# A change to a kernel

A Trainium2 kernel in raw Bass. Each change is traced through the code before it is run; then its result is given, and at the end why.

## The inputs

From the reference program:

~~~python
kernel_name = 'mk_gnn_preln_d1_gnn_r8_5683ff'
_drawn_inputs = setup_inputs
def setup_inputs(seed: int=0):
    np.random.seed(seed)
    _w = jnp.asarray
    def _rec_inputs():
        import jax
        import jax.numpy as jnp
        _gk = jax.random.key(seed)
        x = -8.776e-05 + 1 * jax.random.normal(jax.random.fold_in(_gk, 1), (1250, 512), jnp.float32)
        src = jax.random.randint(jax.random.fold_in(_gk, 2), (40000,), 0, 1250, jnp.int32)
        dst = jnp.minimum((1250 * jax.random.uniform(jax.random.fold_in(_gk, 3), (40000,)) ** 2.0).astype(jnp.int32), 9999)
        _o = jnp.argsort(dst, stable=True)
        src = src[_o]
        dst = dst[_o]
        return (x, src, dst)
    x, src, dst = _rec_inputs()
    def _L0_gnn_setup():
        import jax, jax.numpy as jnp
        import numpy as np
        N_NODES = 1250
        N_EDGES = 20000
        D_FEAT = 512
        OUT_CH = 512
        key = jax.random.key(seed)
        k1, k2, k3, k4 = jax.random.split(key, 4)
        x = jax.random.normal(k1, (N_NODES, D_FEAT), dtype=jnp.float32)
        edge_index = jax.random.randint(k2, (N_EDGES, 2), 0, N_NODES, dtype=jnp.int64)
        W = jax.random.normal(k3, (OUT_CH, 2 * D_FEAT), dtype=jnp.float32) / np.sqrt(2 * D_FEAT)
        b = jax.random.normal(k4, (OUT_CH,), dtype=jnp.float32) * 0.01
        return {'x': x, 'edge_index': edge_index, 'num_local_nodes': N_NODES, 'W': W, 'b': b}
    _L0_gnn_all = _L0_gnn_setup()
    _L0_gnn_in = {k: v for k, v in _L0_gnn_all.items() if k in ('W', 'b')}
    del _L0_gnn_all
    return {'x': x, 'src': src, 'dst': dst, 'L0_gnn_W': _L0_gnn_in['W'], 'L0_gnn_b': _L0_gnn_in['b']}
def setup_inputs(seed=0):
    import zlib
    import numpy as np
    out = dict(_drawn_inputs(seed))
    spreads = {}
    factors = {'L0_gnn_b': 4.142}
    for name, (base, spread) in spreads.items():
        noise = np.random.default_rng([zlib.crc32(name.encode()), seed]).standard_normal(out[name].shape)
        drawn = base * np.exp(spread * noise) if base else spread * noise
        out[name] = jnp.asarray(drawn.astype(out[name].dtype))
    for name, factor in factors.items():
        out[name] = (out[name] * factor).astype(out[name].dtype)
    return out
~~~

## The kernel

This version passes the check below.

~~~python
from contextlib import ExitStack
import concourse.bass as bass
from concourse import mybir
ALU = mybir.AluOpType
ACT = mybir.ActivationFunctionType
F32 = mybir.dt.float32
F16 = mybir.dt.float16
F32R = mybir.dt.float32r
I32 = mybir.dt.int32
P = 128
EPS = 1e-5
GROUP = 2
def bass_gnn_edge_messages(nc, x, src, dst, wt, bias, out):
    N, D = x.shape
    (E,) = src.shape
    KC = D // P
    NB = -(-N // P)
    LAST = N - (NB - 1) * P
    EP = max(p for p in range(1, P + 1) if E % p == 0)
    EC = E // EP
    GS = GROUP * P
    NG = (E + NB * (GS - 1)) // GS
    NT = NG * GROUP
    assert NT <= 512 and EC % NB == 0 and D == 512
    B = 8
    BATCHES = EC // B
    RB = 5
    EARLY = 2
    PAIRS = (NB - EARLY) // 2
    BPT = BATCHES // PAIRS
    FIRST = BPT // 4 * 2
    RG = 6
    RM = 4
    WG = 2
    T = 12
    TURNS = NG // T
    GATHER_AHEAD = 2
    EVEN_LAG = 2
    ODD_LAG = 1
    SPLIT_LAG = 2
    SUM_LAG = 3
    ADD_LAG = 4
    assert GROUP == 2 and T % RG == 0 and T % RM == 0 and RG % WG == 0 and NG % WG == 0 and 2 * RM <= 2 * KC
    assert (NB - EARLY) % 2 == 0 and BATCHES % PAIRS == 0 and BPT % RB == 0
    v_rows = nc.dram_tensor("v_rows", [N, D], F32, kind="Internal").ap()
    with ExitStack() as ctx:
        def sb(name, shape, dt):
            return ctx.enter_context(nc.sbuf_tensor(name, shape, dt))
        def sem(name):
            return ctx.enter_context(nc.semaphore(name))
        bank = [ctx.enter_context(nc.psum_tensor(f"bank{i}", [P, 512], F32)) for i in range(8)]
        acc = sb("acc", [P, NB, D], F32)
        w_sb = sb("w_sb", [P, 2 * KC, D], F32)
        b_sb = sb("b_sb", [P, D], F32)
        iota1 = sb("iota1", [P, P], F32)
        iota16 = sb("iota16", [P, NT], F16)
        pcol = sb("pcol", [P, 1], F32)
        ident = sb("ident", [P, P], F32)
        earlier = sb("earlier", [P, P], F32)
        ones = sb("ones", [P, EC], F32)
        zeros = sb("zeros", [EP, P], F16)
        iota_b = sb("iota_b", [P, P, B], F16)
        group_no = sb("group_no", [P, NG], F32)
        eps_col = sb("eps_col", [P, 1], F32)
        src_i = sb("src_i", [EP, EC], I32)
        dst_i = sb("dst_i", [EP, EC], I32)
        tmp_i = sb("tmp_i", [EP, EC], I32)
        blk_i = sb("blk_i", [EP, EC], I32)
        blk_f = sb("blk_f", [EP, EC], F32)
        node1 = sb("node1", [EP, EC], F32)
        dst_h = sb("dst_h", [EP, EC], F16)
        cnt = sb("cnt", [EP, NB], F32)
        pos = sb("pos", [EP, EC], F32)
        pos_i = sb("pos_i", [EP, EC], I32)
        pos_lo = sb("pos_lo", [EP, EC], F16)
        pos_hi = sb("pos_hi", [EP, EC], F32)
        tot_i = sb("tot_i", [P, NB], I32)
        ngr_i = sb("ngr_i", [P, NB], I32)
        ngr = sb("ngr", [P, NB], F32)
        g_end = sb("g_end", [P, NB], F32)
        g_start = sb("g_start", [P, NB], F32)
        off = sb("off", [P, NB], F32)
        gb_f = sb("gb_f", [P, NG], F32)
        gb_i = sb("gb_i", [1, NG], I32)
        end_i = sb("end_i", [1, NB], I32)
        stats = sb("stats", [P, NB, 6], F32)
        mv = sb("mv", [P, NB, 2], F32)
        std = sb("std", [P, NB], F32)
        rstd = sb("rstd", [P, NB], F32)
        nmr = sb("nmr", [P, NB], F32)
        h = sb("h", [P, 2, D], F32)
        hT = sb("hT", [P, 2, D], F32)
        v_out = sb("v_out", [P, 2, D], F32)
        u_f = sb("u_f", [P, 2, D], F32)
        u2 = sb("u2", [P, 2, NB, D], F32R)
        hot_lo = sb("hot_lo", [EP, RB, P, B], F16)
        hot_lo_d = sb("hot_lo_d", [EP, RB, P, B], F16)
        hot_lo_s = sb("hot_lo_s", [EP, RB, B, P], F16)
        slot_dst = sb("slot_dst", [P, NT], I32)
        slot_node1 = sb("slot_node1", [P, NT], F32)
        window = sb("window", [P, RG * GROUP], I32)
        ident_r = sb("ident_r", [P, P], F32R)
        hot = sb("hot", [P, RG, GROUP, P], F32R)
        hotT = sb("hotT", [P, 2, GROUP, P], F32R)
        ring = sb("ring", [P, max(RG * GROUP * D * 4, RB * B * NT * 2, 2 * NB * EC * 4) // 4], F32)
        v_t = ring[:, 0:RG * GROUP * D].rearrange("p (r t d) -> p r t d", t=GROUP, d=D)
        msg_high = sb("msg_high", [P, RM, D], F32R)
        msg_low = sb("msg_low", [P, RM, D], F32R)
        pre, msg = w_sb[:, 0:RM, :], w_sb[:, RM:2 * RM, :]
        flat = ring[0:EP, :]
        in_blk, running = (flat[:, n * NB * EC:(n + 1) * NB * EC].rearrange("p (b c) -> p b c", b=NB)
                           for n in range(2))
        hot_hi = flat.bitcast(F16)[:, 0:RB * B * NT].rearrange("p (m c t) -> p m c t", m=RB, c=B)
        place_d, place_s = bank[0], bank[1]
        ps_hT, ps_cnt = bank[2], bank[3]
        ps_u, ps_v = bank[4:6], bank[6:8]
        ps_spread = bank[0:4]
        ps_hotT = [bank[i] for i in (4, 5)]
        ps_agg = [bank[i] for i in (6, 7)]
        src_in, dst_in, b_in = sem("src_in"), sem("dst_in"), sem("b_in")
        w_in = [sem(f"w_in{i}") for i in range(2)]
        x_in = [sem(f"x_in{i}") for i in range(2)]
        rest_zero = sem("rest_zero")
        first_consts, consts = sem("first_consts"), sem("consts")
        masks = sem("masks")
        dve_step = sem("dve_step")
        counted, summed = sem("counted"), sem("summed")
        mv_ready, std_ready, norm_ready = sem("mv_ready"), sem("std_ready"), sem("norm_ready")
        h_ready, hT_done, hT_ready = sem("h_ready"), sem("hT_done"), sem("hT_ready")
        u_done, v_done = sem("u_done"), sem("v_done")
        u_biased, u_high, u_low = sem("u_biased"), sem("u_high"), sem("u_low")
        v_copied = sem("v_copied")
        v_stored = [sem(f"v_stored{i}") for i in range(2)]
        room = sem("room")
        lo_ready, operands_d, operands_s = sem("lo_ready"), sem("operands_d"), sem("operands_s")
        dst_table, nodes_ready, groups_ready = sem("dst_table"), sem("nodes_ready"), sem("groups_ready")
        window_ready = sem("window_ready")
        v_landed = [[sem(f"v_landed{r}_{t}") for t in range(GROUP)] for r in range(RG)]
        hot_ready, hotT_done, hotT_ready = sem("hot_ready"), sem("hotT_done"), sem("hotT_ready")
        spread = [sem(f"spread{t}") for t in range(GROUP)]
        u_placed, pre_ready = sem("u_placed"), sem("pre_ready")
        msg_ready = [sem(f"msg_ready{t}") for t in range(GROUP)]
        split_ready = sem("split_ready")
        gathers_let = sem("gathers_let")
        summed_groups, added = sem("summed_groups"), sem("added")
        out_stored = sem("out_stored")
        def nth(i, j):
            return i * T + j
        def nth_in_place(i, j):
            return i * (T // RG) + j // RG + 1
        def exists(i, j):
            return not isinstance(i, int) or 0 <= nth(i, j) < NG
        def at_least(i, j, n):
            return not isinstance(i, int) or nth(i, j) >= n
        def turns(eng, step, steps):
            for j in range(T):
                step(0, j)
            with eng.Fori(1, TURNS) as i:
                for j in range(T):
                    step(i, j)
            for k in range(TURNS * T, steps):
                step(k // T, k % T)
        def is_block(g):
            return not isinstance(g, int) or g < NB
        def prepare_turns(eng, block_work, batch, ahead=False, between=None):
            def turn(o):
                for par in range(2):
                    own = range(FIRST) if par == 0 else range(FIRST, BPT)
                    if ahead:
                        block_work(o * 2 + EARLY + par, par, o)
                    for m in own:
                        batch(o * BPT + m, m % RB)
                        if m == own[1] and not ahead:
                            block_work(o * 2 + EARLY + par, par, o)
            with eng.Fori(0, PAIRS - 1) as o:
                turn(o)
            if between is not None:
                between()
            turn(PAIRS - 1)
        block = ctx.enter_context(nc.Block())
        @block.sync
        def _(sp):
            sp.dma_start(acc[:, 0:EARLY, :], x[0:EARLY * P, :].rearrange("(b p) d -> p b d", p=P)).then_inc(x_in[0], 16)
            sp.dma_start(src_i[:], src.rearrange("(p c) -> p c", p=EP)).then_inc(src_in, 16)
            for part in range(2):
                sp.dma_start(w_sb[:, part * KC:(part + 1) * KC, :],
                             wt[part * D:(part + 1) * D, :].rearrange("(c p) o -> p c o", p=P)).then_inc(w_in[part], 16)
            sp.dma_start(acc[:, EARLY:NB - 1, :],
                         x[EARLY * P:(NB - 1) * P, :].rearrange("(b p) d -> p b d", p=P)).then_inc(x_in[1], 16)
            sp.wait_ge(rest_zero, 1)
            sp.dma_start(acc[0:LAST, NB - 1, :], x[(NB - 1) * P:N, :]).then_inc(x_in[1], 16)
            sp.dma_start(dst_i[:], dst.rearrange("(p c) -> p c", p=EP)).then_inc(dst_in, 16)
            sp.dma_start(b_sb[:], bias.rearrange("(a d) -> a d", a=1).to_broadcast([P, D])).then_inc(b_in, 16)
            for g in range(NB):
                rows = P if g < NB - 1 else LAST
                sp.wait_ge(v_copied, g + 1)
                sp.dma_start(v_rows[g * P:g * P + rows, :], v_out[0:rows, g % 2, :]).then_inc(v_stored[g % 2], 16)
            sp.wait_ge(groups_ready, 2)
            for g in range(NB - 1):
                end = sp.value_load(end_i[0:1, g:g + 1], min_val=1, max_val=NG)
                sp.wait_ge(added, end)
                sp.dma_start(out[g * P:(g + 1) * P, :], acc[:, g, :]).then_inc(out_stored, 16)
            sp.wait_ge(added, NG)
            sp.dma_start(out[(NB - 1) * P:N, :], acc[0:LAST, NB - 1, :]).then_inc(out_stored, 16)
            sp.wait_ge(out_stored, 16 * NB)
        @block.gpsimd
        def _(pool):
            nc.gpsimd.iota(iota1[:], pattern=[[1, P]], base=1, channel_multiplier=0,
                           allow_small_or_imprecise_dtypes=True).then_inc(first_consts, 1)
            nc.gpsimd.iota(pcol[:], pattern=[[1, 1]], base=1, channel_multiplier=1,
                           allow_small_or_imprecise_dtypes=True).then_inc(first_consts, 1)
            nc.gpsimd.memset(acc[:, NB - 1, :], 0.0).then_inc(rest_zero, 1)
            nc.gpsimd.memset(zeros[:], 0.0).then_inc(consts, 1)
            nc.gpsimd.iota(iota16[:], pattern=[[1, NT]], base=0, channel_multiplier=0,
                           allow_small_or_imprecise_dtypes=True).then_inc(consts, 1)
            nc.gpsimd.iota(iota_b[:], pattern=[[1, P], [0, B]], base=0, channel_multiplier=0,
                           allow_small_or_imprecise_dtypes=True).then_inc(consts, 1)
            nc.gpsimd.iota(group_no[:], pattern=[[1, NG]], base=0, channel_multiplier=0,
                           allow_small_or_imprecise_dtypes=True).then_inc(consts, 1)
            for g in range(NB):
                pool.wait_ge(u_high, g + 1)
                nc.gpsimd.tensor_tensor(u2[:, 1, g, :], u_f[:, g % 2, :], u2[:, 0, g, :],
                                        ALU.subtract).then_inc(u_low, 1)
            for par in range(2):
                pool.wait_ge(v_stored[par], 16 * ((NB + 1 - par) // 2))
            pool.wait_ge(window_ready, 1)
            def gather(j, t, **add):
                r = j % RG
                nc.gpsimd.indirect_dma_start(
                    out=v_t[:, r, t, :], out_offset=None, in_=v_rows,
                    in_offset=bass.IndirectOffsetOnAxis(ap=window[:, r * GROUP + t:r * GROUP + t + 1], axis=0),
                    **add).then_inc(v_landed[r][t], 16)
            for j in range(GATHER_AHEAD):
                gather(j, 1)
            def step(i, j):
                pool.wait_ge(u_placed, nth(i, j) + 1)
                pool.sem_inc(gathers_let, 1)
                gather(j, 0, compute_op=ALU.add)
                if exists(i, j + GATHER_AHEAD):
                    if at_least(i, j + GATHER_AHEAD, RG):
                        pool.wait_ge(pre_ready, nth(i, j + GATHER_AHEAD - RG) + 1)
                        pool.sem_inc(gathers_let, 1)
                    gather(j + GATHER_AHEAD, 1)
            turns(pool, step, NG)
        @block.vector
        def _(dve):
            chain = [0]
            def link(ins):
                chain[0] += 1
                ins.then_inc(dve_step, 1)
                dve.wait_ge(dve_step, chain[0])
            def statistics(first, last, part):
                dve.wait_ge(x_in[part], 16 if part == 0 else 32)
                for b in range(first, last):
                    rows = P if b < NB - 1 else LAST
                    ins = nc.vector.bn_stats(stats[0:rows, b, :], acc[0:rows, b, :])
                link(ins)
                for b in range(first, last):
                    rows = P if b < NB - 1 else LAST
                    ins = nc.vector.bn_aggr(mv[0:rows, b, :], stats[0:rows, b, :])
                ins.then_inc(mv_ready, 1)
            def norms(first, last, part):
                dve.wait_ge(std_ready, part + 1)
                link(nc.vector.reciprocal(rstd[:, first:last], std[:, first:last]))
                nc.vector.scalar_tensor_tensor(nmr[:, first:last], mv[:, first:last, 0], -1.0, rstd[:, first:last],
                                               ALU.mult, ALU.mult).then_inc(norm_ready, 1)
            def bias_u(g, par, o):
                dve.wait_ge(u_done, g + 1)
                if o is not None:
                    dve.wait_ge(u_low, g - 1)
                nc.vector.tensor_tensor(u_f[:, par, :], ps_u[par][:], b_sb[:], ALU.add).then_inc(u_biased, 1)
            nc.vector.memset(ones[:], 1.0)
            nc.vector.memset(eps_col[:], EPS)
            nc.vector.memset(mv[:, NB - 1, :], 0.0)
            dve.wait_ge(first_consts, 2)
            nc.vector.tensor_scalar(ident[:], iota1[:], pcol[:], None, ALU.is_equal)
            nc.vector.tensor_scalar(earlier[:], iota1[:], pcol[:], None, ALU.is_gt).then_inc(masks, 1)
            nc.vector.tensor_scalar(ident_r[:], iota1[:], pcol[:], None, ALU.is_equal)
            statistics(0, EARLY, 0)
            dve.wait_ge(src_in, 16)
            nc.vector.tensor_scalar(blk_i[:], src_i[:], 7, None, ALU.arith_shift_right)
            link(nc.vector.tensor_scalar(tmp_i[:], src_i[:], P - 1, None, ALU.bitwise_and))
            norms(0, EARLY, 0)
            nc.vector.tensor_scalar(node1[:], tmp_i[:], 1.0, None, ALU.add)
            link(nc.vector.tensor_copy(blk_f[:], blk_i[:]))
            for b in range(NB):
                last = nc.vector.tensor_scalar(in_blk[:, b, :], blk_f[:], float(b), None, ALU.is_equal)
            link(last)
            for b in range(NB):
                last = nc.vector.tensor_tensor_scan(running[:, b, :], ones[0:EP, 0:EC], in_blk[:, b, :],
                                                    0.0, ALU.mult, ALU.add)
            link(last)
            nc.vector.tensor_copy(cnt[:], running[:, :, EC - 1]).then_inc(counted, 1)
            dve.wait_ge(summed, 1)
            link(nc.vector.tensor_scalar(tot_i[:], ps_cnt[:, 16:16 + NB], float(GS - 1), None, ALU.add))
            link(nc.vector.tensor_scalar(ngr_i[:], tot_i[:], GS.bit_length() - 1, None, ALU.arith_shift_right))
            link(nc.vector.tensor_copy(ngr[:], ngr_i[:]))
            link(nc.vector.tensor_tensor_scan(g_end[:], ones[:, 0:NB], ngr[:], 0.0, ALU.mult, ALU.add))
            link(nc.vector.tensor_tensor(g_start[:], g_end[:], ngr[:], ALU.subtract))
            link(nc.vector.tensor_scalar(off[:], g_start[:], float(GS), -1.0, ALU.mult, ALU.add))
            link(nc.vector.tensor_tensor(off[0:EP, :], off[0:EP, :], ps_cnt[0:EP, 0:NB], ALU.add))
            statistics(EARLY, NB, 1)
            for b in range(NB):
                last = nc.vector.scalar_tensor_tensor(running[:, b, :], running[:, b, :], off[0:EP, b:b + 1],
                                                      in_blk[:, b, :], ALU.add, ALU.mult)
                if b == 0:
                    norms(EARLY, NB, 1)
                    dve.wait_ge(b_in, 16)
                    bias_u(0, 0, None)
            link(last)
            bias_u(1, 1, None)
            link(nc.vector.tensor_reduce(pos[:], running[:].rearrange("p b c -> p c b"),
                                         mybir.AxisListType.X, ALU.add))
            link(nc.vector.tensor_copy(pos_i[:], pos[:]))
            nc.vector.tensor_scalar(blk_i[:], pos_i[:], 7, None, ALU.arith_shift_right)
            link(nc.vector.tensor_scalar(tmp_i[:], pos_i[:], P - 1, None, ALU.bitwise_and))
            nc.vector.tensor_copy(pos_lo[:], tmp_i[:])
            nc.vector.tensor_copy(pos_hi[:], blk_i[:])
            dve.wait_ge(dst_in, 16)
            link(nc.vector.tensor_copy(dst_h[:], dst_i[:]))
            dve.wait_ge(consts, 4)
            def group_blocks():
                link(nc.vector.tensor_scalar(gb_f[:], group_no[:], g_end[:, 0:1], None, ALU.is_ge))
                for b in range(1, NB - 1):
                    link(nc.vector.scalar_tensor_tensor(gb_f[:], group_no[:], g_end[:, b:b + 1], gb_f[:],
                                                        ALU.is_ge, ALU.add))
                nc.vector.tensor_scalar(end_i[:], g_end[0:1, :], 1.0, None, ALU.max).then_inc(groups_ready, 1)
                nc.vector.tensor_copy(gb_i[:], gb_f[0:1, :]).then_inc(groups_ready, 1)
            def batch(m, par):
                dve.wait_ge(room, m + 1)
                cols = bass.ds(m * B, B)
                def over_slots(t):
                    return t[:, cols].rearrange("p (a c) -> p a c", a=1).to_broadcast([EP, P, B])
                nc.vector.tensor_tensor(hot_lo[:, par], iota_b[0:EP], over_slots(pos_lo),
                                        ALU.is_equal).then_inc(lo_ready, 1)
                for c in range(B):
                    nc.vector.tensor_scalar(hot_hi[:, par, c, :], iota16[0:EP, :], pos_hi[:, bass.ds(m * B + c, 1)],
                                            None, ALU.is_equal)
                dve.wait_ge(lo_ready, m + 1)
                nc.vector.tensor_tensor(hot_lo_d[:, par], hot_lo[:, par], over_slots(dst_h),
                                        ALU.mult).then_inc(operands_d, 1)
            prepare_turns(dve, bias_u, batch, between=group_blocks)
            dve.wait_ge(room, BATCHES + RB)
            nc.vector.tensor_copy(slot_node1[:], place_s[:, 0:NT]).then_inc(nodes_ready, 1)
            dve.wait_ge(nodes_ready, 1)
            def one_hots(i, j):
                if at_least(i, j, RG):
                    dve.wait_ge(summed_groups, nth(i, j - RG) + 1)
                of_slot = slot_node1[:, bass.ds(nth(i, j) * GROUP, GROUP)].rearrange("p (t a) -> p t a", a=1)
                nc.vector.tensor_tensor(hot[:, j % RG], iota1[:].rearrange("p (a n) -> p a n", a=1).to_broadcast([P, GROUP, P]),
                                        of_slot.to_broadcast([P, GROUP, P]), ALU.is_equal).then_inc(hot_ready, 1)
            one_hots(0, 0)
            one_hots(0, 1)
            def step(i, j):
                g = j - ADD_LAG
                if at_least(i, g, 0):
                    b = dve.value_load(gb_i[0:1, bass.ds(nth(i, g), 1)], min_val=0, max_val=NB - 1)
                    dve.wait_ge(summed_groups, nth(i, g) + 1)
                    if at_least(i, g, 1):
                        dve.wait_ge(added, nth(i, g))
                    a = acc[:, bass.ds(b, 1), :].rearrange("p a d -> p (a d)")
                    nc.vector.tensor_tensor(a, a, ps_agg[g % 2][:], ALU.add).then_inc(added, 1)
                if exists(i, j + 2):
                    one_hots(i, j + 2)
                if exists(i, j):
                    dve.wait_ge(v_landed[j % RG][1], 16 * nth_in_place(i, j))
                    dve.wait_ge(spread[1], nth(i, j) + 1)
                    nc.vector.tensor_tensor(pre[:, j % RM, :], v_t[:, j % RG, 1, :], ps_spread[j % 2 * GROUP + 1][:],
                                            ALU.add).then_inc(pre_ready, 1)
                g = j - SPLIT_LAG
                if exists(i, g):
                    dve.wait_ge(msg_ready[1], nth(i, g) + 1)
                    nc.vector.scalar_tensor_tensor(msg_low[:, g % RM, :], pre[:, g % RM, :], 0.0,
                                                   msg_high[:, g % RM, :], ALU.max,
                                                   ALU.subtract).then_inc(split_ready, 1)
            turns(dve, step, NG + ADD_LAG)
        @block.scalar
        def _(act):
            def normalize(g, par):
                nc.scalar.activation(h[:, par, :], acc[:, bass.ds(g, 1), :].rearrange("p a d -> p (a d)"),
                                     ACT.Relu, bias=nmr[:, bass.ds(g, 1)],
                                     scale=rstd[:, bass.ds(g, 1)]).then_inc(h_ready, 1)
            def turned_h(g, par):
                act.wait_ge(hT_done, g + 1)
                nc.scalar.copy(hT[:, par, :], ps_hT[:]).then_inc(hT_ready, 1)
            def parts(g, par, o):
                act.wait_ge(v_done, g + 1)
                if o is not None:
                    act.wait_ge(v_stored[par], 16 * (o + 1))
                nc.scalar.copy(v_out[:, par, :], ps_v[par][:]).then_inc(v_copied, 1)
                act.wait_ge(u_biased, g + 1)
                nc.scalar.copy(u2[:, 0, bass.ds(g, 1), :].rearrange("p a d -> p (a d)"),
                               u_f[:, par, :]).then_inc(u_high, 1)
            act.wait_ge(mv_ready, 1)
            nc.scalar.activation(std[:, 0:EARLY], mv[:, 0:EARLY, 1], ACT.Sqrt, bias=eps_col[:]).then_inc(std_ready, 1)
            act.wait_ge(norm_ready, 1)
            for g in range(EARLY):
                normalize(g, g)
            turned_h(0, 0)
            turned_h(1, 1)
            act.wait_ge(mv_ready, 2)
            nc.scalar.activation(std[:, EARLY:NB], mv[:, EARLY:NB, 1], ACT.Sqrt,
                                 bias=eps_col[:]).then_inc(std_ready, 1)
            act.wait_ge(norm_ready, 2)
            normalize(2, 0)
            normalize(3, 1)
            act.wait_ge(v_done, 1)
            turned_h(2, 0)
            parts(0, 0, None)
            parts(1, 1, None)
            def block_work(g, par, o):
                parts(g, par, o)
                if is_block(g + 1):
                    turned_h(g + 1, 1 - par)
                if is_block(g + 2):
                    normalize(g + 2, par)
            def batch(m, par):
                act.wait_ge(lo_ready, m + 1)
                for c in range(B):
                    ins = nc.scalar.activation(hot_lo_s[:, par, c, :], hot_lo[:, par, :, c], ACT.Copy,
                                               scale=node1[:, bass.ds(m * B + c, 1)])
                ins.then_inc(operands_s, 1)
            prepare_turns(act, block_work, batch)
            act.wait_ge(room, BATCHES + RB)
            nc.scalar.copy(window[:], place_d[:, 0:RG * GROUP]).then_inc(window_ready, 1)
            nc.scalar.copy(slot_dst[:], place_d[:, 0:NT]).then_inc(dst_table, 1)
            def turned(i, j):
                act.wait_ge(hotT_done, nth(i, j) + 1)
                nc.scalar.copy(hotT[:, j % 2].rearrange("p t n -> p (t n)"),
                               ps_hotT[j % 2][:, 0:GROUP * P]).then_inc(hotT_ready, 1)
            turned(0, 0)
            act.wait_ge(dst_table, 1)
            def step(i, j):
                if exists(i, j + 1):
                    turned(i, j + 1)
                if exists(i, j):
                    act.wait_ge(spread[0], nth(i, j) + 1)
                    nc.scalar.copy(v_t[:, j % RG, 0, :], ps_spread[j % 2 * GROUP][:]).then_inc(u_placed, 1)
                g = j - ODD_LAG
                if exists(i, g):
                    if not exists(i, j + 1):
                        act.wait_ge(summed_groups, nth(i, g - RM) + 1)
                    act.wait_ge(pre_ready, nth(i, g) + 1)
                    nc.scalar.activation(msg_high[:, g % RM, :], pre[:, g % RM, :], ACT.Relu).then_inc(msg_ready[1], 1)
                g = j - EVEN_LAG
                if exists(i, g):
                    act.wait_ge(v_landed[g % RG][0], 16 * nth_in_place(i, g))
                    nc.scalar.activation(msg[:, g % RM, :], v_t[:, g % RG, 0, :], ACT.Relu).then_inc(msg_ready[0], 1)
                    if g % WG == WG - 1 and exists(i, g + RG):
                        w = (g - WG + 1) % RG * GROUP
                        nc.scalar.copy(window[:, w:w + WG * GROUP],
                                       slot_dst[:, bass.ds(nth(i, g - WG + 1 + RG) * GROUP, WG * GROUP)])
            turns(act, step, NG + EVEN_LAG)
        @block.tensor
        def _(pe):
            def turn_h(g, par):
                pe.wait_ge(h_ready, g + 1)
                for c in range(KC):
                    last = nc.tensor.transpose(ps_hT[:, c * P:(c + 1) * P], h[:, par, c * P:(c + 1) * P], ident[:])
                last.then_inc(hT_done, 1)
            def product(g, par, o, between=None):
                pe.wait_ge(hT_ready, g + 1)
                if o is not None:
                    pe.wait_ge(u_biased, g - 1)
                else:
                    pe.wait_ge(w_in[0], 16)
                for c in range(KC):
                    last = nc.tensor.matmul(ps_u[par][:], hT[:, par, c * P:(c + 1) * P], w_sb[:, c, :],
                                            start=(c == 0), stop=(c == KC - 1))
                last.then_inc(u_done, 1)
                if between is not None:
                    between()
                if o is not None:
                    pe.wait_ge(v_copied, g - 1)
                else:
                    pe.wait_ge(w_in[1], 16)
                for c in range(KC):
                    last = nc.tensor.matmul(ps_v[par][:], hT[:, par, c * P:(c + 1) * P], w_sb[:, KC + c, :],
                                            start=(c == 0), stop=(c == KC - 1))
                last.then_inc(v_done, 1)
            pe.sem_inc(room, RB)
            pe.wait_ge(masks, 1)
            turn_h(0, 0)
            pe.wait_ge(hT_ready, 1)
            turn_h(1, 1)
            def sum_counts():
                pe.wait_ge(counted, 1)
                nc.tensor.matmul(ps_cnt[0:EP, 0:NB], earlier[0:EP, 0:EP], cnt[:], start=True, stop=True)
                nc.tensor.matmul(ps_cnt[:, 16:16 + NB], ones[0:EP, 0:P], cnt[:], start=True, stop=True).then_inc(summed, 1)
            product(0, 0, None, between=sum_counts)
            product(1, 1, None)
            turn_h(2, 0)
            pe.wait_ge(consts, 2)
            for table in (place_d, place_s):
                nc.tensor.matmul(table[:, 0:NT], zeros[:], iota16[0:EP, :], start=True, stop=False,
                                 skip_group_check=True)
            def block_work(g, par, o):
                product(g, par, o)
                if is_block(g + 1):
                    turn_h(g + 1, 1 - par)
            def batch(m, par):
                pe.wait_ge(operands_d, m + 1)
                pe.wait_ge(operands_s, m + 1)
                for c in range(B):
                    end = isinstance(m, int) and m == BATCHES - 1 and c == B - 1
                    nc.tensor.matmul(place_d[:, 0:NT], hot_lo_d[:, par, :, c], hot_hi[:, par, c, :],
                                     start=False, stop=end, skip_group_check=True)
                    last = nc.tensor.matmul(place_s[:, 0:NT], hot_lo_s[:, par, c, :], hot_hi[:, par, c, :],
                                            start=False, stop=end, skip_group_check=True)
                last.then_inc(room, 1)
            prepare_turns(pe, block_work, batch, ahead=True)
            pe.wait_ge(nodes_ready, 1)
            pe.wait_ge(groups_ready, 2)
            pe.wait_ge(u_low, NB)
            def turn_hots(i, j):
                pe.wait_ge(hot_ready, nth(i, j) + 1)
                for t in range(GROUP):
                    last = nc.tensor.matmul(ps_hotT[j % 2][:, t * P:(t + 1) * P], hot[:, j % RG, t, :], ident_r[:],
                                            start=True, stop=True)
                last.then_inc(hotT_done, 1)
            turn_hots(0, 0)
            def step(i, j):
                if exists(i, j + 1):
                    turn_hots(i, j + 1)
                if exists(i, j):
                    b = pe.value_load(gb_i[0:1, bass.ds(nth(i, j), 1)], min_val=0, max_val=NB - 1)
                    pe.wait_ge(hotT_ready, nth(i, j) + 1)
                    if not exists(i, j + 1):
                        pe.wait_ge(pre_ready, nth(i, j) - 1)
                    for t in range(GROUP):
                        for part in range(2):
                            last = nc.tensor.matmul(
                                ps_spread[j % 2 * GROUP + t][:], hotT[:, j % 2, t, :],
                                u2[:, part, bass.ds(b, 1), :].rearrange("p a d -> p (a d)"),
                                start=(part == 0), stop=(part == 1))
                        last.then_inc(spread[t], 1)
                g = j - SUM_LAG
                if at_least(i, g, 0):
                    if not exists(i, j + 1):
                        pe.wait_ge(added, nth(i, g) - 1)
                    pe.wait_ge(split_ready, nth(i, g) + 1)
                    nc.tensor.matmul(ps_agg[g % 2][:], hot[:, g % RG, 1, :], msg_high[:, g % RM, :],
                                     start=True, stop=False)
                    nc.tensor.matmul(ps_agg[g % 2][:], hot[:, g % RG, 1, :], msg_low[:, g % RM, :],
                                     start=False, stop=False)
                    pe.wait_ge(msg_ready[0], nth(i, g) + 1)
                    nc.tensor.matmul(ps_agg[g % 2][:], hot[:, g % RG, 0, :].bitcast(F32), msg[:, g % RM, :],
                                     start=False, stop=True).then_inc(summed_groups, 1)
            turns(pe, step, NG + SUM_LAG)
def kernel(**inputs):
    import numpy as np
    import concourse.bacc as bacc
    from concourse.bass_utils import run_bass_kernel_spmd
    nc = bacc.Bacc("TRN2", target_bir_lowering=False, num_devices=1)
    laid = {
        "x": np.ascontiguousarray(inputs["x"]),
        "src": np.ascontiguousarray(inputs["src"]),
        "dst": np.ascontiguousarray(inputs["dst"]),
        "wt": np.ascontiguousarray(np.asarray(inputs["L0_gnn_W"]).T),
        "bias": np.ascontiguousarray(inputs["L0_gnn_b"]),
    }
    args = {k: nc.dram_tensor(f"in_{k}", a.shape, mybir.dt.from_np(a.dtype), kind="ExternalInput").ap()
            for k, a in laid.items()}
    out = nc.dram_tensor("out_0", laid["x"].shape, F32, kind="ExternalOutput").ap()
    bass_gnn_edge_messages(nc, args["x"], args["src"], args["dst"], args["wt"], args["bias"], out)
    r = run_bass_kernel_spmd(nc, [{f"in_{k}": a for k, a in laid.items()}], core_ids=[0])
    return r.results[0]["out_0"]
~~~

## The check

Each version is built for the chip and then run in the instruction-level simulator with its race detector on. The run must end, and the outputs must be finite and agree with the reference within bounds. A version can fail by a data race, a semaphore race, a deadlock, NaN or inf, wrong values, a read of memory that it has not written, or a refusal by the build. The simulator fills memory that was never written with NaN and refuses most reads of bytes that still belong to an earlier tile. The race detector takes semaphore waits and drains, with what follows from them, as order. Queue order serves between TensorE's matmuls and transposes, except in the row-tile case below; on another engine it does not order a compute instruction's write after an earlier compute instruction's read, whatever the distance. It also counts as data races, when nothing orders them, two engines on one PSUM bank and 32-partition quadrant, reads included; two matmuls from different row tiles of one tiling mode into one bank and quadrant; and two Pool instructions in which different Q7 cores both read or both write the same 16 partitions, the cores being counted from each operand's start partition. A wait on an engine's compute instruction covers its earlier compute instructions. Most reads of SBUF or PSUM bytes last written under another tensor's name are refused, padding included.

## Change 1, to the kernel above

~~~diff
--- before.py
+++ after.py
@@ -5,6 +5,7 @@
 ACT = mybir.ActivationFunctionType
 F32 = mybir.dt.float32
 F16 = mybir.dt.float16
+BF16 = mybir.dt.bfloat16
 F32R = mybir.dt.float32r
 I32 = mybir.dt.int32
 P = 128
@@ -21,7 +22,10 @@
     GS = GROUP * P
     NG = (E + NB * (GS - 1)) // GS
     NT = NG * GROUP
-    assert NT <= 512 and EC % NB == 0 and D == 512
+    assert NT <= 512 and EC % NB == 0 and D == 512 and N <= 2048
+    FRACTION, BIAS = 23, 127
+    NODE_EXP = BIAS - P // 2
+    LOW = 10
     B = 8
     BATCHES = EC // B
     RB = 5
@@ -65,10 +69,12 @@
         src_i = sb("src_i", [EP, EC], I32)
         dst_i = sb("dst_i", [EP, EC], I32)
         tmp_i = sb("tmp_i", [EP, EC], I32)
+        dst_1024 = sb("dst_1024", [EP, EC], I32)
         blk_i = sb("blk_i", [EP, EC], I32)
         blk_f = sb("blk_f", [EP, EC], F32)
-        node1 = sb("node1", [EP, EC], F32)
-        dst_h = sb("dst_h", [EP, EC], F16)
+        node_exp = sb("node_exp", [EP, EC], I32)
+        sign = sb("sign", [EP, EC], F32)
+        dst_frac = sb("dst_frac", [EP, EC], F32)
         cnt = sb("cnt", [EP, NB], F32)
         pos = sb("pos", [EP, EC], F32)
         pos_i = sb("pos_i", [EP, EC], I32)
@@ -94,9 +100,9 @@
         u_f = sb("u_f", [P, 2, D], F32)
         u2 = sb("u2", [P, 2, NB, D], F32R)
         hot_lo = sb("hot_lo", [EP, RB, P, B], F16)
-        hot_lo_d = sb("hot_lo_d", [EP, RB, P, B], F16)
-        hot_lo_s = sb("hot_lo_s", [EP, RB, B, P], F16)
+        hot_lo_d = sb("hot_lo_d", [EP, RB, B, P], F16)
         slot_dst = sb("slot_dst", [P, NT], I32)
+        node_bits, low_bits, high_bits = (sb(n, [P, NT], I32) for n in ("node_bits", "low_bits", "high_bits"))
         slot_node1 = sb("slot_node1", [P, NT], F32)
         window = sb("window", [P, RG * GROUP], I32)
         ident_r = sb("ident_r", [P, P], F32R)
@@ -110,13 +116,11 @@
         flat = ring[0:EP, :]
         in_blk, running = (flat[:, n * NB * EC:(n + 1) * NB * EC].rearrange("p (b c) -> p b c", b=NB)
                            for n in range(2))
-        hot_hi = flat.bitcast(F16)[:, 0:RB * B * NT].rearrange("p (m c t) -> p m c t", m=RB, c=B)
-        place_d, place_s = bank[0], bank[1]
+        hot_hi = flat.bitcast(BF16)[:, 0:RB * B * NT].rearrange("p (m c t) -> p m c t", m=RB, c=B)
+        place = bank[0]
         ps_hT, ps_cnt = bank[2], bank[3]
         ps_u, ps_v = bank[4:6], bank[6:8]
-        ps_spread = bank[0:4]
-        ps_hotT = [bank[i] for i in (4, 5)]
-        ps_agg = [bank[i] for i in (6, 7)]
+        ps_agg, ps_hotT, ps_spread = bank[0:2], bank[2:4], bank[4:8]
         src_in, dst_in, b_in = sem("src_in"), sem("dst_in"), sem("b_in")
         w_in = [sem(f"w_in{i}") for i in range(2)]
         x_in = [sem(f"x_in{i}") for i in range(2)]
@@ -132,8 +136,9 @@
         v_copied = sem("v_copied")
         v_stored = [sem(f"v_stored{i}") for i in range(2)]
         room = sem("room")
-        lo_ready, operands_d, operands_s = sem("lo_ready"), sem("operands_d"), sem("operands_s")
-        dst_table, nodes_ready, groups_ready = sem("dst_table"), sem("nodes_ready"), sem("groups_ready")
+        dst_ready = sem("dst_ready")
+        lo_ready, operands_hi, operands_lo = sem("lo_ready"), sem("operands_hi"), sem("operands_lo")
+        heads_ready, tables_ready, groups_ready = sem("heads_ready"), sem("tables_ready"), sem("groups_ready")
         window_ready = sem("window_ready")
         v_landed = [[sem(f"v_landed{r}_{t}") for t in range(GROUP)] for r in range(RG)]
         hot_ready, hotT_done, hotT_ready = sem("hot_ready"), sem("hotT_done"), sem("hotT_ready")
@@ -182,6 +187,7 @@
         def _(sp):
             sp.dma_start(acc[:, 0:EARLY, :], x[0:EARLY * P, :].rearrange("(b p) d -> p b d", p=P)).then_inc(x_in[0], 16)
             sp.dma_start(src_i[:], src.rearrange("(p c) -> p c", p=EP)).then_inc(src_in, 16)
+            sp.dma_start(dst_i[:], dst.rearrange("(p c) -> p c", p=EP)).then_inc(dst_in, 16)
             for part in range(2):
                 sp.dma_start(w_sb[:, part * KC:(part + 1) * KC, :],
                              wt[part * D:(part + 1) * D, :].rearrange("(c p) o -> p c o", p=P)).then_inc(w_in[part], 16)
@@ -189,7 +195,6 @@
                          x[EARLY * P:(NB - 1) * P, :].rearrange("(b p) d -> p b d", p=P)).then_inc(x_in[1], 16)
             sp.wait_ge(rest_zero, 1)
             sp.dma_start(acc[0:LAST, NB - 1, :], x[(NB - 1) * P:N, :]).then_inc(x_in[1], 16)
-            sp.dma_start(dst_i[:], dst.rearrange("(p c) -> p c", p=EP)).then_inc(dst_in, 16)
             sp.dma_start(b_sb[:], bias.rearrange("(a d) -> a d", a=1).to_broadcast([P, D])).then_inc(b_in, 16)
             for g in range(NB):
                 rows = P if g < NB - 1 else LAST
@@ -279,9 +284,9 @@
             statistics(0, EARLY, 0)
             dve.wait_ge(src_in, 16)
             nc.vector.tensor_scalar(blk_i[:], src_i[:], 7, None, ALU.arith_shift_right)
-            link(nc.vector.tensor_scalar(tmp_i[:], src_i[:], P - 1, None, ALU.bitwise_and))
+            link(nc.vector.tensor_scalar(tmp_i[:], src_i[:], P - 1, FRACTION, ALU.bitwise_and, ALU.logical_shift_left))
             norms(0, EARLY, 0)
-            nc.vector.tensor_scalar(node1[:], tmp_i[:], 1.0, None, ALU.add)
+            nc.vector.tensor_scalar(node_exp[:], tmp_i[:], float((NODE_EXP + 1) << FRACTION), None, ALU.add)
             link(nc.vector.tensor_copy(blk_f[:], blk_i[:]))
             for b in range(NB):
                 last = nc.vector.tensor_scalar(in_blk[:, b, :], blk_f[:], float(b), None, ALU.is_equal)
@@ -291,6 +296,12 @@
                                                     0.0, ALU.mult, ALU.add)
             link(last)
             nc.vector.tensor_copy(cnt[:], running[:, :, EC - 1]).then_inc(counted, 1)
+            dve.wait_ge(dst_in, 16)
+            nc.vector.tensor_scalar(dst_1024[:], dst_i[:], LOW, None, ALU.arith_shift_right)
+            link(nc.vector.tensor_scalar(tmp_i[:], dst_i[:], (1 << LOW) - 1, None, ALU.bitwise_and))
+            nc.vector.tensor_scalar(sign[:], dst_1024[:], -2.0, 1.0, ALU.mult, ALU.add)
+            link(nc.vector.tensor_scalar(dst_frac[:], tmp_i[:], 2.0 ** -LOW, 1.0, ALU.mult, ALU.add))
+            nc.vector.tensor_tensor(dst_frac[:], dst_frac[:], sign[:], ALU.mult).then_inc(dst_ready, 1)
             dve.wait_ge(summed, 1)
             link(nc.vector.tensor_scalar(tot_i[:], ps_cnt[:, 16:16 + NB], float(GS - 1), None, ALU.add))
             link(nc.vector.tensor_scalar(ngr_i[:], tot_i[:], GS.bit_length() - 1, None, ALU.arith_shift_right))
@@ -315,9 +326,7 @@
             nc.vector.tensor_scalar(blk_i[:], pos_i[:], 7, None, ALU.arith_shift_right)
             link(nc.vector.tensor_scalar(tmp_i[:], pos_i[:], P - 1, None, ALU.bitwise_and))
             nc.vector.tensor_copy(pos_lo[:], tmp_i[:])
-            nc.vector.tensor_copy(pos_hi[:], blk_i[:])
-            dve.wait_ge(dst_in, 16)
-            link(nc.vector.tensor_copy(dst_h[:], dst_i[:]))
+            link(nc.vector.tensor_copy(pos_hi[:], blk_i[:]))
             dve.wait_ge(consts, 4)
             def group_blocks():
                 link(nc.vector.tensor_scalar(gb_f[:], group_no[:], g_end[:, 0:1], None, ALU.is_ge))
@@ -334,15 +343,25 @@
                 nc.vector.tensor_tensor(hot_lo[:, par], iota_b[0:EP], over_slots(pos_lo),
                                         ALU.is_equal).then_inc(lo_ready, 1)
                 for c in range(B):
-                    nc.vector.tensor_scalar(hot_hi[:, par, c, :], iota16[0:EP, :], pos_hi[:, bass.ds(m * B + c, 1)],
-                                            None, ALU.is_equal)
-                dve.wait_ge(lo_ready, m + 1)
-                nc.vector.tensor_tensor(hot_lo_d[:, par], hot_lo[:, par], over_slots(dst_h),
-                                        ALU.mult).then_inc(operands_d, 1)
+                    col = bass.ds(m * B + c, 1)
+                    last = nc.vector.tensor_scalar(hot_hi[:, par, c, :], iota16[0:EP, :], pos_hi[:, col],
+                                                   node_exp[:, col].bitcast(F32), ALU.is_equal, ALU.mult)
+                last.then_inc(operands_hi, 1)
             prepare_turns(dve, bias_u, batch, between=group_blocks)
+            def decode(first, last):
+                bits = place[:, first:last].bitcast(I32)
+                for field, shift, mask in ((node_bits, FRACTION, 2 * BIAS + 1), (low_bits, FRACTION - LOW, (1 << LOW) - 1),
+                                           (high_bits, 31 - LOW, 1 << LOW)):
+                    ins = nc.vector.tensor_scalar(field[:, first:last], bits, shift, mask,
+                                                  ALU.arith_shift_right, ALU.bitwise_and)
+                link(ins)
+                nc.vector.tensor_tensor(slot_dst[:, first:last], low_bits[:, first:last], high_bits[:, first:last],
+                                        ALU.add).then_inc(heads_ready, 1)
+                nc.vector.tensor_scalar(slot_node1[:, first:last], node_bits[:, first:last], -float(NODE_EXP), 0.0,
+                                        ALU.add, ALU.max).then_inc(tables_ready, 1)
             dve.wait_ge(room, BATCHES + RB)
-            nc.vector.tensor_copy(slot_node1[:], place_s[:, 0:NT]).then_inc(nodes_ready, 1)
-            dve.wait_ge(nodes_ready, 1)
+            decode(0, RG * GROUP)
+            dve.wait_ge(tables_ready, 1)
             def one_hots(i, j):
                 if at_least(i, j, RG):
                     dve.wait_ge(summed_groups, nth(i, j - RG) + 1)
@@ -351,6 +370,8 @@
                                         of_slot.to_broadcast([P, GROUP, P]), ALU.is_equal).then_inc(hot_ready, 1)
             one_hots(0, 0)
             one_hots(0, 1)
+            decode(RG * GROUP, NT)
+            dve.wait_ge(tables_ready, 2)
             def step(i, j):
                 g = j - ADD_LAG
                 if at_least(i, g, 0):
@@ -417,19 +438,19 @@
             def batch(m, par):
                 act.wait_ge(lo_ready, m + 1)
                 for c in range(B):
-                    ins = nc.scalar.activation(hot_lo_s[:, par, c, :], hot_lo[:, par, :, c], ACT.Copy,
-                                               scale=node1[:, bass.ds(m * B + c, 1)])
-                ins.then_inc(operands_s, 1)
+                    ins = nc.scalar.activation(hot_lo_d[:, par, c, :], hot_lo[:, par, :, c], ACT.Copy,
+                                               scale=dst_frac[:, bass.ds(m * B + c, 1)])
+                ins.then_inc(operands_lo, 1)
+            act.wait_ge(dst_ready, 1)
             prepare_turns(act, block_work, batch)
-            act.wait_ge(room, BATCHES + RB)
-            nc.scalar.copy(window[:], place_d[:, 0:RG * GROUP]).then_inc(window_ready, 1)
-            nc.scalar.copy(slot_dst[:], place_d[:, 0:NT]).then_inc(dst_table, 1)
+            act.wait_ge(heads_ready, 1)
+            nc.scalar.copy(window[:], slot_dst[:, 0:RG * GROUP]).then_inc(window_ready, 1)
             def turned(i, j):
                 act.wait_ge(hotT_done, nth(i, j) + 1)
                 nc.scalar.copy(hotT[:, j % 2].rearrange("p t n -> p (t n)"),
                                ps_hotT[j % 2][:, 0:GROUP * P]).then_inc(hotT_ready, 1)
             turned(0, 0)
-            act.wait_ge(dst_table, 1)
+            act.wait_ge(heads_ready, 2)
             def step(i, j):
                 if exists(i, j + 1):
                     turned(i, j + 1)
@@ -491,25 +512,21 @@
             product(1, 1, None)
             turn_h(2, 0)
             pe.wait_ge(consts, 2)
-            for table in (place_d, place_s):
-                nc.tensor.matmul(table[:, 0:NT], zeros[:], iota16[0:EP, :], start=True, stop=False,
-                                 skip_group_check=True)
+            nc.tensor.matmul(place[:, 0:NT], zeros[:], iota16[0:EP, :], start=True, stop=False,
+                             skip_group_check=True)
             def block_work(g, par, o):
                 product(g, par, o)
                 if is_block(g + 1):
                     turn_h(g + 1, 1 - par)
             def batch(m, par):
-                pe.wait_ge(operands_d, m + 1)
-                pe.wait_ge(operands_s, m + 1)
+                pe.wait_ge(operands_lo, m + 1)
+                pe.wait_ge(operands_hi, m + 1)
                 for c in range(B):
                     end = isinstance(m, int) and m == BATCHES - 1 and c == B - 1
-                    nc.tensor.matmul(place_d[:, 0:NT], hot_lo_d[:, par, :, c], hot_hi[:, par, c, :],
-                                     start=False, stop=end, skip_group_check=True)
-                    last = nc.tensor.matmul(place_s[:, 0:NT], hot_lo_s[:, par, c, :], hot_hi[:, par, c, :],
+                    last = nc.tensor.matmul(place[:, 0:NT], hot_lo_d[:, par, c, :], hot_hi[:, par, c, :],
                                             start=False, stop=end, skip_group_check=True)
                 last.then_inc(room, 1)
             prepare_turns(pe, block_work, batch, ahead=True)
-            pe.wait_ge(nodes_ready, 1)
             pe.wait_ge(groups_ready, 2)
             pe.wait_ge(u_low, NB)
             def turn_hots(i, j):
~~~

### Trace

1. The diff in order.
 - Constants: BF16, `FRACTION=23`, `BIAS=127`, `NODE_EXP=63`, `LOW=10`.
 - Buffers: `node1`, `dst_h` and `hot_lo_s` go; `dst_1024`, `node_exp`, `sign`, `dst_frac`, `node_bits`, `low_bits` and `high_bits` arrive; `hot_lo_d` becomes [EP, RB, B, P].
 - `hot_hi` becomes a BF16 view of `ring`.
 - Banks: one `place` (bank 0); `ps_agg` 0-1, `ps_hotT` 2-3, `ps_spread` 4-7.
 - Semaphores: `dst_ready`, `operands_hi`, `operands_lo`, `heads_ready` and `tables_ready` replace four.
 - SP: the `dst_i` load moves earlier.
 - Vector: `node_exp`, the dst fields, the two-scalar `hot_hi`, `decode` twice.
 - Scalar: `hot_lo_d` scaled by `dst_frac`; `window` copied from `slot_dst`.
 - Tensor: one table, one matmul per column; the wait on `nodes_ready` goes.

2. Sizes. E=40000, so EP=125, EC=320, NB=10, NG=42550//256=166, NT=332, BATCHES=40, PAIRS=4, BPT=10. SBUF per partition: three [EP,EC] 4-byte tensors add 3840, the three bit fields add 3984, while `dst_h` frees 640 and `hot_lo_s` 10240. The net is a shrink. Semaphores grow by one.

3. Does the node half encode exactly? `tmp_i` is `(src & 127) << 23`, at most 127<<23 = 1065353216, within int32. Adding `float(64 << 23)` happens in fp32, but every operand is a multiple of 2^23 with an 8-bit factor, so the sum is exact, at most 191<<23 < 2^31. Read as F32 it is 2^(k-63), from 2^-63 to 2^64. That is a power of two, exact in BF16.

4. Does the dst half? dst is below 1250, so `dst_1024` is 0 or 1 and `sign` is +1 or -1. `dst_frac` is 1 + low/1024, ten mantissa bits, exact in FP16 through the ScalarE Copy with `scale`. The product carries sign, exponent k+64 and ten fraction bits. Each slot holds at most one edge, so the fp32 sum has one non-zero term. Other terms are +0 or -0; added to the +0 written by the zeros matmul they leave +0.

5. Decoding. Shift 23 and mask 255 gives k+64; minus 63 gives k+1, which is the old `node1`. Shift 13 and mask 1023 gives low. Shift 21 and mask 1024 puts bit 31 on bit 10. An empty slot is word 0: -63 clamps to 0 by `ALU.max`, and `slot_dst` is 0, as before. A row-0 gather there meets an all-zero one-hot. The adds stay below 2^24, so they are exact.

6. Operand legality. VectorE reads PSUM as 4-byte words, one tensor input, writing SBUF; shift and mask are both bit operations. The Trainium skill's page on DVE scalar operands says two pointer scalars must share a dtype: `pos_hi` is F32 and `node_exp[...]` is bitcast to F32. The matmul takes FP16 stationary with BF16 moving; both are 2-byte floats. The Trainium skill does not state a rule on mixing them, and no printed line forbids it. This is the residual doubt.

7. Vector order in the dst section. Is `tmp_i` overwritten while `node_exp` reads it? The `link` on `blk_f` waits for a later instruction, covering that read. `dst_1024` is covered by the link on `tmp_i`; `sign` by the link on `dst_frac`; the in-place multiply increments `dst_ready`. The next `tmp_i` write comes after many links. `pos_lo` is covered by the link on `pos_hi`. Every read has its wait.

8. Batch rings. At m=0, `room` is 5 and the wait is for 1. At m=5 Vector waits for 6, which is batch 0 finished on PE. PE finished it after `operands_lo` 1 (ScalarE has read `hot_lo` slot 0) and `operands_hi` 1. So Vector's overwrite of `hot_lo` and `hot_hi` is ordered. ScalarE's overwrite of `hot_lo_d` waits `lo_ready` 6, which follows Vector's `room` wait. The removed self-wait on `lo_ready` guarded only the dropped multiply. `operands_hi` sits on the last of eight writes and covers the first seven. At m=39, `room` reaches 45. ScalarE's `dst_frac` is guarded by `dst_ready`.

9. Does moving the dst load or adding waits form a cycle? SP issues that load before any wait. Vector's `dst_in` wait depends on nothing else. `dst_ready` precedes the `summed` wait and every batch. None forms.

10. Bank 0: Vector's second `decode` reads columns 12..331 while PE goes on. PE first writes bank 0 in the sum for g=0, in step j=3, after `pe.wait_ge(split_ready, 1)`. Vector issues that split in its step j=2, after `dve.wait_ge(tables_ready, 2)`, which follows the link on the bit reads. The read is over. Bank 1 has no earlier user.

11. Banks 2 and 3. `turn_hots(0, 0)` writes bank 2, once `ps_hT`; ScalarE's last copy gave `hT_ready` 10, awaited in `product(9)`. Bank 3's `ps_cnt` reads are linked long before the first `hot_ready`.

12. Banks 4 to 7. First `ps_spread` writes follow `pe.wait_ge(u_low, NB)`. `u_low` 10 follows `u_high` 10, which ScalarE issues after its ninth-block `v_copied` and after `u_biased` 10. Both `ps_u` and `ps_v` reads are therefore done. Steady-state rotation indexes by the same parity with disjoint banks.

13. Tables after the batches. Vector waits `room` 45 and decodes columns 0..11. `one_hots(0,0)` and `(0,1)` use columns 0..3 after `tables_ready` 1. `one_hots(0,2)` comes after 2. ScalarE waits `heads_ready` 1 for columns 0..11, then 2 before `step`, whose refills start at column 12. Between, `turned(0, 0)` needs only PE and `hot_ready` 1, so Vector reaches its second decode without it.

14. Aliases. Pool's first gather into `ring` follows `window_ready`, which follows `heads_ready`, then `room` 45: PE's last `hot_hi` reads are over. `pre` and `msg` over `w_sb` are written after `spread` waits, behind all products. The removed `nodes_ready` wait on PE is replaced for bank 0 by step 10 and for `hot` by `hot_ready`.

15. Weighing. No fault was met. The riskiest new access is the second decode's read of bank 0 against the first `ps_agg` matmul, closed by `split_ready` behind `tables_ready` 2. The mixed-dtype matmul remains the small doubt. The forecast is a pass.

Verdict before the run: it passes the check (chance of passing: 88 in 100).

### Result

The version passed the check.

## Why change 1 passed

A near version failed with a data race:

~~~text
PsumBankConflict: PSUM bank conflict (core 0): PE WRITE(bank0) and the earlier DVE READ(bank0) both use PSUM bank 0, partitions 0-31, and nothing orders them: the earlier instruction is DVE instruction #474 and engine PE is only synchronized with DVE instructions through #471.
Prior Instruction I-1667 : DVE TensorScalarPtr out=[dt.int32@high_bits_set+12:[[332, 128], [1, 320]]] in=[dt.int32@bank0_set+12:[[512, 128], [1, 320]], 21, 1024] op0=AluOpType.arith_shift_right reverse0=False op1=AluOpType.bitwise_and reverse1=False apply_transpose=False is_tensor_scalar_addr=False is_scalar_tensor_tensor=False is_tensor_tensor_scan=False negate_second_output=False  update:S[dve_step]++1
[cut]
~~~

From that version to this one:

~~~diff
--- before.py
+++ after.py
@@ -121,7 +121,5 @@
         ps_hT, ps_cnt = bank[2], bank[3]
         ps_u, ps_v = bank[4:6], bank[6:8]
-        ps_spread = bank[0:4]
-        ps_hotT = [bank[i] for i in (4, 5)]
-        ps_agg = [bank[i] for i in (6, 7)]
+        ps_agg, ps_hotT, ps_spread = bank[0:2], bank[2:4], bank[4:8]
         src_in, dst_in, b_in = sem("src_in"), sem("dst_in"), sem("b_in")
         w_in = [sem(f"w_in{i}") for i in range(2)]
~~~

The place most easily broken is bank 0. `decode(RG * GROUP, NT)` still reads `place` there after both `one_hots` calls have let PE start.

In this version `ps_agg, ps_hotT, ps_spread = bank[0:2], bank[2:4], bank[4:8]`, so PE's first later write of bank 0 is the sum for group 0, in step j=3. It waits `pe.wait_ge(split_ready, nth(i, g) + 1)`. Vector issues that split in step j=2, after `dve.wait_ge(tables_ready, 2)` and the `link` on the third bit read.

The near version had `ps_spread = bank[0:4]`. Its group 0 spread writes bank 0 in step j=0, behind `hot_ready` 2 at most. The message names the read: shift 21, mask 1024, 320 columns, into `high_bits`, DVE #474. PE was synchronized through #471, likely `one_hots(0, 1)`, with the three bit reads after it. The PE instruction is cut off, so the spread matmul is likely.

The rule is in the check and the message, and the Trainium skill's PSUM page agrees: two engines on one bank and quadrant must be ordered, even at different columns.

The kernel before the change had spread on bank 0 too. There ScalarE's copies of `place_d` preceded `hotT_ready`, and PE waited `nodes_ready` for Vector's read of `place_s`.

The trace in hindsight. The forecast was right. Step 10 decided it: it names the second decode's columns 12..331, the first `ps_agg` matmul in step j=3 and the `split_ready` 1 that orders them. Step 12 covers the other half, the new spread banks 4 to 7, through `u_low` 10. Step 6 left open whether an FP16 stationary operand may meet a BF16 moving one; the result settles that for the build and the simulator, while a chip run is not shown (not run).

To carry over. When a change splits a PSUM read so that part of it comes after the signal that releases TensorE, find TensorE's next write of that bank and check that its wait covers the late read, whatever columns the two touch.
